# # Earlier first-iteration slots for pair transposes, routing logits, the value projection and the third root, with the first routing-bias add moved later on the vector engine

A Trainium2 kernel in raw Bass, reviewed for correctness before it was run.

## The reference

~~~python
import numpy as np
import jax
import jax.numpy as jnp
def _softmax(x, axis=-1):
    return jax.nn.softmax(x, axis=axis)
def _gelu(x):
    return jax.nn.gelu(x, approximate=True)
def _silu(x):
    return jax.nn.silu(x)
def _sigmoid(x):
    return jax.nn.sigmoid(x)
def _layernorm(x, axis=-1, eps=1e-05):
    m = jnp.mean(x, axis=axis, keepdims=True)
    v = jnp.var(x, axis=axis, keepdims=True)
    return (x - m) / jnp.sqrt(v + eps)
def _scatter_add(tgt, idx, src, axis=0):
    return tgt.at[idx].add(src)
def _segment_sum(src, seg, n):
    return jax.ops.segment_sum(src, seg, n)
kernel_name = 'mk_prb_d1_jaxref_r8_b3f696'
def setup_inputs(seed: int=0):
    np.random.seed(seed)
    _w = jnp.asarray
    def _L0_attn_setup():
        import jax, jax.numpy as jnp
        import numpy as np
        B, S, DM = (2, 256, 128)
        H, F = (16, 16)
        DH = DM // H
        EPS = 1e-09
        X_NORM = float(np.sqrt(np.sqrt(F)))
        X2_NORM = float(np.sqrt(F))
        def feature_map(x):
            x2 = (x[..., :, None] * x[..., None, :]).reshape(*x.shape[:-1], F * F)
            x2 = x2 / jnp.sqrt(jnp.asarray(2.0, x.dtype))
            ones = jnp.ones_like(x[..., :1])
            return jnp.concatenate([ones, x / X_NORM, x2 / X2_NORM], axis=-1)
        key = jax.random.key(seed)
        k0, k1, k2, k3, k4 = jax.random.split(key, 5)
        hidden_states = jax.random.normal(k0, (B, S, DM), dtype=jnp.float32)
        scale = 1.0 / np.sqrt(DM)
        Wq = jax.random.normal(k1, (DM, H * F), dtype=jnp.float32) * scale
        Wk = jax.random.normal(k2, (DM, H * F), dtype=jnp.float32) * scale
        Wv = jax.random.normal(k3, (DM, H * DH), dtype=jnp.float32) * scale
        Wo = jax.random.normal(k4, (H * DH, DM), dtype=jnp.float32) * scale
        return {'hidden_states': hidden_states, 'Wq': Wq, 'Wk': Wk, 'Wv': Wv, 'Wo': Wo}
    _L0_attn_in = _L0_attn_setup()
    def _L0_ffn_setup():
        import jax, jax.numpy as jnp
        import numpy as np
        H = 128
        I = 64
        E = 8
        K = 2
        SI = I * 2
        B, S = (2, 128)
        def _mlp(x, gw, uw, dw):
            return jax.nn.silu(x @ gw.T) * (x @ uw.T) @ dw.T
        key = jax.random.key(seed)
        ks = jax.random.split(key, 9)
        s = 0.02
        return {'x': jax.random.normal(ks[0], (B, S, H), jnp.float32), 'gate_w': jax.random.normal(ks[1], (E, H), jnp.float32) * s, 'lb_bias': jnp.zeros((E,), jnp.float32), 'expert_gate_w': jax.random.normal(ks[2], (E, I, H), jnp.float32) * s, 'expert_up_w': jax.random.normal(ks[3], (E, I, H), jnp.float32) * s, 'expert_down_w': jax.random.normal(ks[4], (E, H, I), jnp.float32) * s, 'shared_gate_w': jax.random.normal(ks[5], (SI, H), jnp.float32) * s, 'shared_up_w': jax.random.normal(ks[6], (SI, H), jnp.float32) * s, 'shared_down_w': jax.random.normal(ks[7], (H, SI), jnp.float32) * s}
    _L0_ffn_in = _L0_ffn_setup()
    _d = {'L0_attn_hidden_states': _L0_attn_in['hidden_states'], 'L0_attn_Wq': _L0_attn_in['Wq'], 'L0_attn_Wk': _L0_attn_in['Wk'], 'L0_attn_Wv': _L0_attn_in['Wv'], 'L0_attn_Wo': _L0_attn_in['Wo'], 'L0_ffn_gate_w': _L0_ffn_in['gate_w'], 'L0_ffn_lb_bias': _L0_ffn_in['lb_bias'], 'L0_ffn_expert_gate_w': _L0_ffn_in['expert_gate_w'], 'L0_ffn_expert_up_w': _L0_ffn_in['expert_up_w'], 'L0_ffn_expert_down_w': _L0_ffn_in['expert_down_w'], 'L0_ffn_shared_gate_w': _L0_ffn_in['shared_gate_w'], 'L0_ffn_shared_up_w': _L0_ffn_in['shared_up_w'], 'L0_ffn_shared_down_w': _L0_ffn_in['shared_down_w']}
    _x0 = _d['L0_attn_hidden_states']
    _d['L0_attn_hidden_states'] = jax.random.normal(jax.random.fold_in(jax.random.key(seed), 1), (16, 512, 128), dtype=_x0.dtype)
    del _x0
    return _d
def reference(L0_attn_hidden_states, L0_attn_Wq, L0_attn_Wk, L0_attn_Wv, L0_attn_Wo, L0_ffn_gate_w, L0_ffn_lb_bias, L0_ffn_expert_gate_w, L0_ffn_expert_up_w, L0_ffn_expert_down_w, L0_ffn_shared_gate_w, L0_ffn_shared_up_w, L0_ffn_shared_down_w):
    def _L0_attn_ref(hidden_states, Wq, Wk, Wv, Wo):
        import jax, jax.numpy as jnp
        import numpy as np
        B, S, DM = (2, 256, 128)
        H, F = (16, 16)
        DH = DM // H
        EPS = 1e-09
        X_NORM = float(np.sqrt(np.sqrt(F)))
        X2_NORM = float(np.sqrt(F))
        def feature_map(x):
            x2 = (x[..., :, None] * x[..., None, :]).reshape(*x.shape[:-1], F * F)
            x2 = x2 / jnp.sqrt(jnp.asarray(2.0, x.dtype))
            ones = jnp.ones_like(x[..., :1])
            return jnp.concatenate([ones, x / X_NORM, x2 / X2_NORM], axis=-1)
        b, s, _ = hidden_states.shape
        q = (hidden_states @ Wq).reshape(b, s, H, F).transpose(0, 2, 1, 3)
        k = (hidden_states @ Wk).reshape(b, s, H, F).transpose(0, 2, 1, 3)
        v = (hidden_states @ Wv).reshape(b, s, H, DH).transpose(0, 2, 1, 3)
        q = feature_map(q)
        k = feature_map(k)
        qk = jnp.einsum('bhsd,bhtd->bhst', q, k)
        qk = jnp.tril(qk)
        qkv = jnp.einsum('bhst,bhtv->bhsv', qk, v)
        denom = jnp.einsum('bhsd,bhsd->bhs', q, jnp.cumsum(k, axis=2))
        out = qkv / (denom[..., None] + EPS)
        out = out.transpose(0, 2, 1, 3).reshape(b, s, H * DH)
        return out @ Wo
    def _L0_ffn_ref(x, gate_w, lb_bias, expert_gate_w, expert_up_w, expert_down_w, shared_gate_w, shared_up_w, shared_down_w):
        import jax, jax.numpy as jnp
        import numpy as np
        H = 128
        I = 64
        E = 8
        K = 2
        SI = I * 2
        B, S = (2, 128)
        def _mlp(x, gw, uw, dw):
            return jax.nn.silu(x @ gw.T) * (x @ uw.T) @ dw.T
        b, s, h = x.shape
        xf = x.reshape(-1, h)
        logits = xf @ gate_w.T + lb_bias
        scores = jax.nn.sigmoid(logits.astype(jnp.float32))
        topw, topi = jax.lax.top_k(scores, K)
        topw = (topw / (topw.sum(-1, keepdims=True) + 1e-08)).astype(x.dtype)
        out = jnp.zeros_like(xf)
        for e in range(E):
            m = topi == e
            sel = m.any(axis=-1)
            cnt = m.sum()
            wmean = (topw * m).sum() / jnp.maximum(cnt, 1).astype(topw.dtype)
            y = _mlp(xf, expert_gate_w[e], expert_up_w[e], expert_down_w[e])
            out = out + jnp.where(sel[:, None], y * wmean, jnp.zeros((), x.dtype))
        out = out.reshape(b, s, h)
        out = out + _mlp(x, shared_gate_w, shared_up_w, shared_down_w)
        return out
    x = L0_attn_hidden_states
    xn = _layernorm(x, axis=-1)
    x = x + _L0_attn_ref(xn, L0_attn_Wq, L0_attn_Wk, L0_attn_Wv, L0_attn_Wo) + _L0_ffn_ref(xn, L0_ffn_gate_w, L0_ffn_lb_bias, L0_ffn_expert_gate_w, L0_ffn_expert_up_w, L0_ffn_expert_down_w, L0_ffn_shared_gate_w, L0_ffn_shared_up_w, L0_ffn_shared_down_w)
    return x
_drawn_inputs = setup_inputs
def setup_inputs(seed=0):
    import zlib
    import numpy as np
    out = dict(_drawn_inputs(seed))
    spreads = {'L0_ffn_lb_bias': (0.0, 0.8)}
    factors = {'L0_ffn_gate_w': 8.0,
     'L0_ffn_expert_gate_w': 8.0,
     'L0_ffn_expert_up_w': 8.0,
     'L0_ffn_expert_down_w': 8.0,
     'L0_ffn_shared_gate_w': 8.0,
     'L0_ffn_shared_up_w': 8.0,
     'L0_ffn_shared_down_w': 8.0}
    for name, (base, spread) in spreads.items():
        noise = np.random.default_rng([zlib.crc32(name.encode()), seed]).standard_normal(out[name].shape)
        drawn = base * np.exp(spread * noise) if base else spread * noise
        out[name] = jnp.asarray(drawn.astype(out[name].dtype))
    for name, factor in factors.items():
        out[name] = (out[name] * factor).astype(out[name].dtype)
    return out
~~~

## The kernel before

This version passed the check below.

Parts that the change does not touch are left out, as marked.

~~~python
import concourse.bass as bass
from concourse import mybir
from contextlib import ExitStack
NB, S, D = 16, 512, 128
H, F, DV = 16, 16, 8
E, I = 8, 64
P = 128
NC = S // P
NT = NB * NC
GROUP = 4
NG = H // GROUP
UNITS = GROUP + 1
SLOTS = NG * UNITS
OCT = 8
NOCT = H // OCT
TILES = E * I // P + 1
HID = TILES * P
PARTS = 3
Q_SLOTS = (0, 1, 2, 0, 1, 0)
K_SLOTS = (0, 0, 0, 1, 1, 2)
KROWS = F * len(Q_SLOTS)
VW = 32
LN_EPS, TOP_EPS, ATT_EPS = 1e-5, 1e-8, 1e-9
MASKS = 2 * GROUP + 1
PAIRS, QUADS, HALVES = NB // 2, NB // 4, 2
X_GROUPS = ((0, 1), (1, 4), (4, PAIRS))
PAIR_SLOT = (None, 2, 3, 4, 8, 9, 10, 11)
LOGIT_SLOT = (3, 5, 10, 12)
V_SLOT, PROJECT_SLOTS = 1, (6, 7, 13, 14)
ROOT_SLOT = 6
SEL_SLOT = 1
SIGMOID_SLOT = (8, 14)
POOL_CHUNKS = (1, 1, 1)
WQ, WK, WV = 0, H * F, 2 * H * F
GATE = WV + H * DV
UP = GATE + HID
WCOLS = UP + HID
def moe_attention_program(nc, x, w_in, w_v, w_o, w_down, w_route, route_bias, out):
    fp32, bf16, fp32r, i32 = mybir.dt.float32, mybir.dt.bfloat16, mybir.dt.float32r, mybir.dt.int32
    ALU, ACT, AX = mybir.AluOpType, mybir.ActivationFunctionType, mybir.AxisListType
    ctx = ExitStack()
    with ctx:
        def sb(name, shape, dt=fp32):
            return ctx.enter_context(nc.sbuf_tensor(name, shape, dt))
        def sem(name):
            return ctx.enter_context(nc.semaphore(name))
        def scratch(name, shape, dt=fp32):
            return nc.dram_tensor(name, shape, dt, kind="Internal").ap()
        sums_d = scratch("sums", [DV + 1, H, S])
        recip_d = scratch("recip", [H, S])
        sel_d = scratch("choices", [NB, E, S], bf16)
        xnT = sb("xnT", [P, NB * S])
        wts = sb("wts", [P, 2, UNITS, 1024])
        q_st = sb("q_stack", [KROWS, NOCT, OCT, S], bf16)
        k_st = sb("k_stack", [KROWS, NOCT, OCT, S], bf16)
        qk_parts = sb("qk_parts", [P, 2 * NOCT, PARTS, S], bf16)
        rest = sb("rest", [P, 2, S])
        w_hi, w_lo = sb("w_hi", [P, WCOLS], fp32r), sb("w_lo", [P, WCOLS], fp32r)
        wv_s, wo_s = sb("wv", [P, H * DV]), sb("wo", [P, D])
        wd_s = sb("wd", [P, TILES, D])
        wr_s, bias_s = sb("wr", [P, VW]), sb("route_bias_s", [P, E])
        xa_hi, xa_lo = sb("xa_hi", [P, S], fp32r), sb("xa_lo", [P, S], fp32r)
        xb_hi, xb_lo = sb("xb_hi", [P, S], fp32r), sb("xb_lo", [P, S], fp32r)
        xv = sb("xv", [P, S])
        vp = sb("v_padded", [P, NC, H, VW])
        raw = sb("raw_sums", [P, NG, S])
        w_raw = raw[:].rearrange("p g s -> p (g s)")[:, 0:WCOLS]
        num, rec, cum, att = sb("num", [P, S]), sb("rec", [P, S]), sb("cum", [P, S]), sb("att", [P, S])
        den, denr, count = sb("den", [P, S // OCT]), sb("denr", [P, S // OCT]), sb("count", [P, S // OCT])
        count_i = sb("count_i", [P, S // OCT], i32)
        ones = sb("ones", [P, S])
        sil = sb("sil", [P, 2, S])
        hid = sb("hid", [P, TILES, S])
        xres, y = sb("xres", [P, NC, D]), sb("y", [P, NC, D])
        ident = sb("ident", [P, P])
        sel = sb("sel", [P, NB, E, NC])
        selT = sb("selT", [P, QUADS, P], bf16)
        chosen = sb("chosen", [P, TILES - 1, S], bf16)
        logit = sb("logit", [P, NT, E])
        stat = sb("stat", [P, NT, 6])
        mean, var, rstd, tmp = (sb(n, [P, NT]) for n in ("mean", "var", "rstd", "tmp"))
        m1, m2, t1, sw = (sb(n, [P, NT]) for n in ("m1", "m2", "t1", "sw"))
        order = sb("order", [P, E])
        per_e, wmean = sb("per_e", [P, HALVES, 2, E]), sb("wmean", [P, 2, E])
        score, one1, one2, rt = (hid[:, n, :].rearrange("p (c e) -> p c e", e=E) for n in range(4))
        quad_logits = sil[:, 0, :]
        xn = [t[:].rearrange("p (c d) -> p c d", d=D) for t in (num, cum, rec, att)]
        ps_s = ctx.enter_context(nc.psum_tensor("ps_s", [P, 2, 1024], fp32))
        ps_av = ctx.enter_context(nc.psum_tensor("ps_av", [P, S], fp32))
        ps_x = [ctx.enter_context(nc.psum_tensor(f"ps_x{n}", [P, S], fp32)) for n in range(3)]
        (B_VT, B_G0, B_U0, B_G1, B_V, B_U1, B_G2, B_U2, B_G3, B_U3, B_G4, B_U4,
         B_Q0, B_K0, B_Q1, B_K1, B_OUT) = (ps_x[n % 3] for n in range(1, 18))
        B_G, B_U, B_P = (B_G0, B_G1, B_G2, B_G3, B_G4), (B_U0, B_U1, B_U2, B_U3, B_U4), (B_Q0, B_K0, B_Q1, B_K1)
        x_in = [sem(f"x_in{g}") for g in range(len(X_GROUPS))]
        wp_in, wp_hi, wp_split, xn_pool_step, xn_pool = (sem(n) for n in (
            "wp_in", "wp_hi", "wp_split", "xn_pool_step", "xn_pool"))
        wmean_copied, quad_ps, quad_ready = sem("wmean_copied"), sem("quad_ps"), sem("quad_ready")
        rstd_ready = sem("rstd_ready")
        w_in_sem, xt_ready, xn_ready, stats_step, rstd_step = (sem(n) for n in (
            "w_in_sem", "xt_ready", "xn_ready", "stats_step", "rstd_step"))
        biased = sem("biased")
        var_ready, sqrt_ready, xnT_ready, logits_ps, logits_ready = (sem(n) for n in (
            "var_ready", "sqrt_ready", "xnT_ready", "logits_ps", "logits_ready"))
        scores_e, route_step, per_e_ready, wmean_ps, wd_ready = (sem(n) for n in (
            "scores_e", "route_step", "per_e_ready", "wmean_ps", "wd_ready"))
        consts, const_step, w_split, w_split_hi, sel_ready = (sem(n) for n in (
            "consts", "const_step", "w_split", "w_split_hi", "sel_ready"))
        table_ready = sem("table_ready")
        turns = sem("turns")
        scores_ready = sem("scores_ready")
        squares_ready = sem("squares_ready")
        masked = sem("masked")
        av_ready = sem("av_ready")
        raw_ready = sem("raw_ready")
        selT_ps, selT_ready, sel_out, chosen_in, hid_masked = (sem(n) for n in (
            "selT_ps", "selT_ready", "sel_out", "chosen_in", "hid_masked"))
        vt_ps, cum_ready = sem("vt_ps"), sem("cum_ready")
        gate_ps, up_ps, silu_ready, hid_ready = sem("gate_ps"), sem("up_ps"), sem("silu_ready"), sem("hid_ready")
        v_ps, vp_ready = sem("v_ps"), sem("vp_ready")
        qk_ps, part0_ready, rest_ready, part1_ready, part2_ready = (sem(n) for n in (
            "qk_ps", "part0_ready", "rest_ready", "part1_ready", "part2_ready"))
        xb_hi_ready, xb_ready, xa_hi_ready, xa_ready, xv_ready = (sem(n) for n in (
            "xb_hi_ready", "xb_ready", "xa_hi_ready", "xa_ready", "xv_ready"))
        den_sum, recip_ready, num_sum, att_ready, out_ps, y_ready = (sem(n) for n in (
            "den_sum", "recip_ready", "num_sum", "att_ready", "out_ps", "y_ready"))
        stack_in = [sem(f"stack_in{o}") for o in range(NOCT)]
        STACK_DMAS = 2 * len(Q_SLOTS)
        xres_in, sums_out, num_in, den_in, recip_out, rec_in, y_out = (sem(n) for n in (
            "xres_in", "sums_out", "num_in", "den_in", "recip_out", "rec_in", "y_out"))
        block = ctx.enter_context(nc.Block())
        def batch_cols(b):
            return bass.ds(b * S, S) if not isinstance(b, int) else slice(b * S, b * S + S)
        def tile_bank(b, t):
            if isinstance(b, int) and b == 0:
                return ps_s[:, t // 2, (t % 2) * S:(t % 2 + 1) * S]
            return B_P[t][:]
        def group_of(k):
            return next(g for g, (k0, k1) in enumerate(X_GROUPS) if k0 <= k < k1)
        def normalised(b, by_pool):
            counts = [POOL_CHUNKS[group_of(a // 2)] for a in range(b + 1)]
            return sum(n if by_pool else NC - n for n in counts)
        def rows_of(t, b):
            return t[bass.ds(b, 1)].rearrange("a (c p) d -> p (a c) d", p=P)
        @block.sync
        def _(sp):
            for g, (k0, k1) in enumerate(X_GROUPS):
                sp.dma_start(xnT[:, 2 * k0 * S:2 * k1 * S].rearrange("p (k d) -> p k d", d=D),
                             x[2 * k0:2 * k1].rearrange("b (c p) d -> p (b c) d", p=P)).then_inc(x_in[g], 16)
                if g == 0:
                    sp.dma_start(w_raw[:, 0:GATE], w_in[:, 0:GATE]).then_inc(wp_in, 16)
            for dst, src in ((wr_s[:, 0:E], w_route), (bias_s[:], route_bias.partition_broadcast(P)),
                             (w_raw[:, GATE:WCOLS], w_in[:, GATE:WCOLS]), (wv_s[:], w_v), (wo_s[:], w_o),
                             (wd_s[:], w_down)):
                sp.dma_start(dst, src).then_inc(w_in_sem, 16)
            def stacks(b, o):
                if not isinstance(b, int) or b > 0:
                    sp.wait_ge(scores_ready, (b - 1) * SLOTS + 2 * UNITS * (o + 1))
                    sp.sem_inc(turns, 1)
                for n, (stack, slots) in enumerate(((q_st, Q_SLOTS), (k_st, K_SLOTS))):
                    tile = 2 * o + n
                    for part, ready in enumerate((part0_ready, part1_ready, part2_ready)):
                        sp.wait_ge(ready, b * 4 + tile + 1)
                        sp.sem_inc(turns, 1)
                        for r in range(len(slots)):
                            if slots[r] == part:
                                sp.dma_start(stack[r * F:(r + 1) * F, o], qk_parts[:, tile, part]).then_inc(stack_in[o], 16)
            def load_chosen(b):
                for half in range(2):
                    src = sel_d[bass.ds(b, 1)].rearrange("a (j t) s -> t a j s", t=2)[half]
                    sp.dma_start(chosen[half * I:(half + 1) * I],
                                 src.to_broadcast([I, TILES - 1, S])).then_inc(chosen_in, 16)
            def iteration(i, attend, experts, project):
                f, n = i - 1, i + 1
                if attend:
                    stacks(i, 1)
                if experts:
                    if not isinstance(f, int) or f > 0:
# ... lines 178 to 219 left out
        def _(pool):
# ... lines 221 to 281 left out
            for u in range(SLOTS):
                mask(0, u)
                for k in range(1, PAIRS):
                    if PAIR_SLOT[k] == u + 2:
                        normalise(k)
            with pool.Fori(1, NB) as i:
                iteration(i)
        @block.scalar
        def _(act):
# ... lines 291 to 344 left out
            def iteration(i, attend, experts, project):
                f, n = i - 1, i + 1
                first, final = (isinstance(i, int) and i == k for k in (0, NB))
                if final:
                    sums_out_of_psum(f, NG - 1)
                project_slots = PROJECT_SLOTS if first else (11, 12, 13, 14)
                for u in range(SLOTS):
                    if attend:
                        square(i, u)
                    if first:
                        for q, slot in enumerate(LOGIT_SLOT):
                            if u == slot:
                                quad_out(q)
                            if u == slot + 1:
                                logits_out(q)
                        if u in PAIR_SLOT:
                            transposed(PAIR_SLOT.index(u))
                        if u in SIGMOID_SLOT:
                            sigmoids(SIGMOID_SLOT.index(u))
                    if u == SEL_SLOT and isinstance(i, int) and i == 1:
                        act.wait_ge(selT_ps, 1)
# ... lines 366 to 369 left out
                    if u == 4 and experts and not final:
                        sums_out_of_psum(f, NG - 1)
                    if u == (V_SLOT if first else 4) and attend:
                        v_out(i)
                    if first and u == ROOT_SLOT:
                        root(2)
                    if attend and u in (9, 14, 19):
# ... lines 377 to 391 left out
                iteration(i, True, True, True)
            iteration(NB - 1, True, True, False)
            iteration(NB, False, True, False)
        @block.vector
        def _(dve):
            steps = {}
            def step(ins, s):
                steps[s.name] = steps.get(s.name, 0) + 1
                ins.then_inc(s, 1)
                dve.wait_ge(s, steps[s.name])
            def split_weights(cols, hi_sem, lo_sem):
                nc.vector.tensor_copy(w_hi[:, cols], w_raw[:, cols]).then_inc(hi_sem, 1)
                dve.wait_ge(hi_sem, 1)
                nc.vector.tensor_tensor(w_lo[:, cols], w_raw[:, cols], w_hi[:, cols].bitcast(fp32),
                                        ALU.subtract).then_inc(lo_sem, 1)
            def statistics(k):
                for c in range(k * 2 * NC, (k + 1) * 2 * NC):
                    nc.vector.bn_stats(stat[:, c, :], xnT[:, c * D:(c + 1) * D]).then_inc(stats_step, 1)
            def mean_and_rstd(g):
                r = slice(2 * NC * X_GROUPS[g][0], 2 * NC * X_GROUPS[g][1])
                dve.wait_ge(stats_step, r.stop)
                nc.vector.tensor_tensor(m1[:, r], stat[:, r, 1], stat[:, r, 4], ALU.subtract).then_inc(rstd_step, 1)
                nc.vector.tensor_tensor(m2[:, r], stat[:, r, 2], stat[:, r, 5], ALU.add).then_inc(rstd_step, 1)
                nc.vector.tensor_tensor(mean[:, r], stat[:, r, 1], stat[:, r, 4], ALU.add).then_inc(rstd_step, 1)
                steps[rstd_step.name] = steps.get(rstd_step.name, 0) + 3
                dve.wait_ge(rstd_step, steps[rstd_step.name])
                step(nc.vector.scalar_tensor_tensor(m1[:, r], m1[:, r], 0.25, m1[:, r], ALU.mult, ALU.mult), rstd_step)
                step(nc.vector.scalar_tensor_tensor(var[:, r], m2[:, r], 1.0 / D, m1[:, r], ALU.mult, ALU.add), rstd_step)
                nc.vector.tensor_scalar(var[:, r], var[:, r], LN_EPS, None, ALU.add).then_inc(var_ready, 1)
                step(nc.vector.tensor_scalar(mean[:, r], mean[:, r], 0.5, None, ALU.mult), rstd_step)
                dve.wait_ge(sqrt_ready, g + 1)
                step(nc.vector.reciprocal(rstd[:, r], tmp[:, r]), rstd_step)
                step(nc.vector.tensor_tensor(t1[:, r], rstd[:, r], rstd[:, r], ALU.mult), rstd_step)
                step(nc.vector.scalar_tensor_tensor(t1[:, r], t1[:, r], -0.5, var[:, r], ALU.mult, ALU.mult), rstd_step)
                nc.vector.scalar_tensor_tensor(rstd[:, r], t1[:, r], 1.5, rstd[:, r], ALU.add,
                                               ALU.mult).then_inc(rstd_ready, 1)
                dve.wait_ge(rstd_ready, g + 1)
            def normalise(k):
                if k >= 2:
                    dve.wait_ge(xt_ready, 2 * (k - 1))
                for b in (2 * k, 2 * k + 1):
                    for c in range(NC - POOL_CHUNKS[group_of(k)]):
                        row = b * NC + c
                        nc.vector.tensor_scalar(xn[b % 4][:, c, :], xnT[:, row * D:row * D + D], mean[:, row:row + 1],
                                                rstd[:, row:row + 1], ALU.subtract, ALU.mult).then_inc(xn_ready, 1)
            def split_x(b, hi, lo, hi_sem, lo_sem):
                nc.vector.tensor_scalar(hi[:], xnT[:, batch_cols(b)], 1.0, None, ALU.mult).then_inc(hi_sem, 1)
                dve.wait_ge(hi_sem, b + 1)
                nc.vector.tensor_tensor(lo[:], xnT[:, batch_cols(b)], hi[:].bitcast(fp32),
                                        ALU.subtract).then_inc(lo_sem, 1)
            def split_tile(b, t):
                r = rest[:, t % 2, :]
                dve.wait_ge(part0_ready, b * 4 + t + 1)
                if t >= 2:
                    dve.wait_ge(part2_ready, b * 4 + t - 1)
                elif not (isinstance(b, int) and b == 0):
                    dve.wait_ge(part2_ready, b * 4 + t - 1)
                nc.vector.tensor_tensor(r, tile_bank(b, t), qk_parts[:, t, 0, :], ALU.subtract).then_inc(rest_ready, 1)
                dve.wait_ge(rest_ready, b * 4 + t + 1)
                nc.vector.tensor_copy(qk_parts[:, t, 1, :], r).then_inc(part1_ready, 1)
                dve.wait_ge(part1_ready, b * 4 + t + 1)
                nc.vector.tensor_tensor(qk_parts[:, t, 2, :], r, qk_parts[:, t, 1, :],
                                        ALU.subtract).then_inc(part2_ready, 1)
            def hidden(b, j):
                dve.wait_ge(up_ps, b * TILES + j + 1)
                dve.wait_ge(silu_ready, b * TILES + j + 1)
                if j == 0 and not (isinstance(b, int) and b == 0):
                    dve.wait_ge(out_ps, b)
                nc.vector.tensor_tensor(hid[:, j, :], B_U[j][:], sil[:, j % 2, :], ALU.mult).then_inc(hid_ready, 1)
            def mask_hidden(b, j):
                if j == 0:
                    dve.wait_ge(chosen_in, b * 32 + 32)
                dve.wait_ge(hid_ready, b * TILES + j + 1)
                nc.vector.tensor_tensor(hid[:, j, :], hid[:, j, :], chosen[:, j, :], ALU.mult).then_inc(hid_masked, 1)
            def copy_xv(b):
                if not isinstance(b, int) or b > 0:
                    dve.wait_ge(v_ps, b)
                nc.vector.tensor_scalar(xv[:], xnT[:, batch_cols(b)], 1.0, None, ALU.mult).then_inc(xv_ready, 1)
            def add_route_bias(h):
                dve.wait_ge(logits_ready, (h + 1) * QUADS // HALVES)
                rows = slice(h * NT // HALVES, (h + 1) * NT // HALVES)
                nc.vector.tensor_tensor(logit[:, rows, :], logit[:, rows, :],
                                        bias_s[:].unsqueeze(1).to_broadcast([P, NT // HALVES, E]),
                                        ALU.add).then_inc(biased, 1)
            def routing(h):
                dve.wait_ge(scores_e, h + 1)
                dve.wait_ge(consts, 4)
                rows = slice(h * NT // HALVES, (h + 1) * NT // HALVES)
                wide = [P, NT // HALVES, E]
                o = order[:].unsqueeze(1).to_broadcast(wide)
                sc, first_one, second_one, r = (t[:, rows, :] for t in (score, one1, one2, rt))
                best1, best2, top = (t[:, rows] for t in (m1, m2, t1))
                def b3(t):
                    return t.unsqueeze(2).to_broadcast(wide)
                def best(m, one):
                    step(nc.vector.tensor_reduce(m, sc, AX.X, ALU.max), route_step)
                    step(nc.vector.tensor_tensor(r, sc, b3(m), ALU.is_equal), route_step)
                    step(nc.vector.tensor_tensor(r, r, o, ALU.mult), route_step)
                    step(nc.vector.tensor_reduce(top, r, AX.X, ALU.max), route_step)
                    step(nc.vector.tensor_tensor(one, r, b3(top), ALU.is_equal), route_step)
                best(best1, first_one)
                step(nc.vector.scalar_tensor_tensor(sc, first_one, -4.0, sc, ALU.mult, ALU.add), route_step)
                best(best2, second_one)
                step(nc.vector.tensor_tensor(r, first_one, second_one, ALU.add), route_step)
                nc.vector.tensor_scalar(
                    sel[:, h * NB // HALVES:(h + 1) * NB // HALVES].rearrange("p b e c -> p b c e"),
                    r.rearrange("p (b c) e -> p b c e", c=NC), 1.0, None, ALU.mult).then_inc(sel_ready, 1)
            def route_weights(h):
                rows = slice(h * NT // HALVES, (h + 1) * NT // HALVES)
                first_one, second_one, r = (t[:, rows, :] for t in (one1, one2, rt))
                best1, best2, total = (t[:, rows] for t in (m1, m2, sw))
                def b3(t):
                    return t.unsqueeze(2).to_broadcast([P, NT // HALVES, E])
                step(nc.vector.tensor_reduce(per_e[:, h, 1, :], r.rearrange("p c e -> p e c"), AX.X, ALU.add), route_step)
                step(nc.vector.scalar_tensor_tensor(total, best1, TOP_EPS, best2, ALU.add, ALU.add), route_step)
                step(nc.vector.reciprocal(total, total), route_step)
                step(nc.vector.tensor_tensor(best1, best1, total, ALU.mult), route_step)
                step(nc.vector.tensor_tensor(best2, best2, total, ALU.mult), route_step)
                step(nc.vector.tensor_tensor(first_one, first_one, b3(best1), ALU.mult), route_step)
                step(nc.vector.tensor_tensor(second_one, second_one, b3(best2), ALU.mult), route_step)
                step(nc.vector.tensor_tensor(r, first_one, second_one, ALU.add), route_step)
                nc.vector.tensor_reduce(per_e[:, h, 0, :], r.rearrange("p c e -> p e c"), AX.X,
                                        ALU.add).then_inc(per_e_ready, 1)
            def mean_weights():
                dve.wait_ge(wmean_ps, 1)
                nc.vector.tensor_copy(wmean[:], B_Q1[:, 0:2 * E].rearrange("p (a e) -> p a e", a=2)).then_inc(wmean_copied, 1)
                dve.wait_ge(wmean_copied, 1)
                step(nc.vector.tensor_scalar(wmean[:, 1, :], wmean[:, 1, :], 1.0, None, ALU.max), route_step)
                step(nc.vector.reciprocal(wmean[:, 1, :], wmean[:, 1, :]), route_step)
                step(nc.vector.tensor_tensor(wmean[:, 0, :], wmean[:, 0, :], wmean[:, 1, :], ALU.mult), route_step)
            def weigh_down():
                dve.wait_ge(w_in_sem, 16 * 6)
                for e in range(E):
                    r = slice(I * (e % 2), I * (e % 2) + I)
                    nc.vector.tensor_scalar(wd_s[r, e // 2, :], wd_s[r, e // 2, :], wmean[r, 0, e:e + 1], None,
                                            ALU.mult).then_inc(wd_ready, 1)
            def token_counts():
                dve.wait_ge(consts, 4)
                step(nc.vector.tensor_single_scalar(count_i[:], count_i[:], S - 1, ALU.bitwise_and), route_step)
                step(nc.vector.tensor_copy(count[:], count_i[:]), route_step)
                step(nc.vector.tensor_scalar(count[:], count[:], 1.0, None, ALU.add), route_step)
            def prepare_group(g):
                dve.wait_ge(x_in[g], 16)
                for k in range(*X_GROUPS[g]):
                    statistics(k)
                if g == 2:
                    add_route_bias(0)
                mean_and_rstd(g)
                for k in range(*X_GROUPS[g]):
                    normalise(k)
                    if g == 2 and k - X_GROUPS[2][0] < 2:
                        split_tile(1, k - X_GROUPS[2][0])
            def iteration(i, attend, experts, project):
                f, n = i - 1, i + 1
                second = isinstance(i, int) and i == 1
                if project and experts:
                    dve.wait_ge(qk_ps, n * 4)
                    split_x(n, xb_hi, xb_lo, xb_hi_ready, xb_ready)
                if experts:
                    dve.wait_ge(vt_ps, f + 1)
                    nc.vector.tensor_tensor_scan(cum[:], ones[:], B_VT[:], 0.0, ALU.mult, ALU.add).then_inc(cum_ready, 1)
                    for j in range(TILES - 1):
                        if second and j < HALVES:
                            route_weights(j)
                        hidden(f, j)
                        if j > 0:
                            mask_hidden(f, j - 1)
                    dve.wait_ge(den_in, f * 16 + 16)
                    if not isinstance(f, int) or f > 0:
                        dve.wait_ge(recip_out, f * 16)
                    nc.vector.scalar_tensor_tensor(den[:], den[:], 2 * ATT_EPS, count[:], ALU.add,
                                                   ALU.add).then_inc(den_sum, 1)
                    dve.wait_ge(den_sum, f + 1)
                    nc.vector.reciprocal(denr[:], den[:]).then_inc(recip_ready, 1)
                    hidden(f, TILES - 1)
                    mask_hidden(f, TILES - 2)
                if attend and experts:
                    dve.wait_ge(up_ps, f * TILES + TILES)
                    split_x(i, xa_hi, xa_lo, xa_hi_ready, xa_ready)
                if not experts:
                    prepare_group(2)
                    routing(0)
                    add_route_bias(1)
                    split_tile(1, 2)
                    split_tile(1, 3)
                    routing(1)
                if project and experts:
                    split_tile(n, 0)
                    if second:
                        mean_weights()
                    if second:
                        weigh_down()
                    split_tile(n, 1)
                if experts:
                    dve.wait_ge(num_in, f * 16 + 16)
                    dve.wait_ge(cum_ready, f + 1)
                    nc.vector.tensor_tensor(cum[:], num[:], cum[:], ALU.add).then_inc(num_sum, 1)
                    dve.wait_ge(num_sum, f + 1)
                    dve.wait_ge(rec_in, f * 16 + 16)
                    if not isinstance(f, int) or f > 0:
                        dve.wait_ge(out_ps, f)
                    nc.vector.tensor_tensor(att[:], cum[:], rec[:], ALU.mult).then_inc(att_ready, 1)
                if project:
                    if experts:
                        split_tile(n, 2)
                        split_tile(n, 3)
                    copy_xv(n)
                if experts:
                    dve.wait_ge(out_ps, f + 1)
                    dve.wait_ge(xres_in, f * 16 + 16)
                    if not isinstance(f, int) or f > 0:
                        dve.wait_ge(y_out, f * 16)
                    nc.vector.tensor_tensor(y[:], B_OUT[:].rearrange("p (c d) -> p c d", d=D), xres[:],
                                            ALU.add).then_inc(y_ready, 1)
            dve.wait_ge(x_in[0], 16)
            statistics(0)
            mean_and_rstd(0)
            normalise(0)
            dve.wait_ge(wp_in, 16)
            split_weights(slice(0, GATE), wp_hi, wp_split)
            dve.wait_ge(xnT_ready, 1)
            split_x(0, xb_hi, xb_lo, xb_hi_ready, xb_ready)
            copy_xv(0)
            token_counts()
            for t in range(4):
                split_tile(0, t)
            prepare_group(1)
            iteration(0, True, False, True)
            iteration(1, True, True, True)
            with dve.Fori(2, NB - 1) as i:
                iteration(i, True, True, True)
            iteration(NB - 1, True, True, False)
            iteration(NB, False, True, False)
        @block.tensor
        def _(pe):
            pe.wait_ge(consts, 4)
            def transpose_pair(k):
                if k >= 1:
                    pe.wait_ge(xnT_ready, 2 * k)
                for b in (2 * k, 2 * k + 1):
                    pe.wait_ge(xn_ready, normalised(b, False))
                    pe.wait_ge(xn_pool, normalised(b, True))
                    for c in range(NC):
                        last = nc.tensor.transpose(ps_x[b % 2][:, c * P:(c + 1) * P], xn[b % 4][:, c, :], ident[:])
                    last.then_inc(xt_ready, 1)
            def routing_logits(q):
                pe.wait_ge(xnT_ready, 4 * q + 4)
                if q == 0:
                    pe.wait_ge(w_in_sem, 16 * 6)
                else:
                    pe.wait_ge(logits_ready, q)
                for j in range(4):
                    last = nc.tensor.matmul(ps_x[2][32 * j:32 * j + VW, :], wr_s[:], xnT[:, batch_cols(4 * q + j)],
                                            start=True, stop=True)
                last.then_inc(quad_ps, 1)
            def transpose_logits(q):
                pe.wait_ge(quad_ready, q + 1)
                for c in range(NC):
                    last = nc.tensor.transpose(ps_x[2][:, c * P:(c + 1) * P], quad_logits[:, c * P:(c + 1) * P], ident[:])
                last.then_inc(logits_ps, 1)
            def three(bank, col, hi, lo, stop=True):
                nc.tensor.matmul(bank, w_hi[:, col:col + P], hi[:], start=True, stop=False)
                nc.tensor.matmul(bank, w_lo[:, col:col + P], hi[:], start=False, stop=False)
                return nc.tensor.matmul(bank, w_hi[:, col:col + P], lo[:], start=False, stop=stop)
            def project_tile(b, t):
                o, n = divmod(t, 2)
                col = (WQ, WK)[n] + o * P
                three(tile_bank(b, t), col, xb_hi, xb_lo).then_inc(qk_ps, 1)
            def scores(b, u):
                g, j = divmod(u, UNITS)
                o = g // 2
                if not (isinstance(b, int) and b == 0 and u < 2):
                    pe.wait_ge(squares_ready, b * SLOTS + u - 1)
                if u % (2 * UNITS) == 0:
                    pe.wait_ge(stack_in[o], b * (16 * STACK_DMAS) + 16 * STACK_DMAS)
                def chunk(head, key, dst):
                    h = head % OCT
                    return nc.tensor.matmul(dst, k_st[:, o, h, key * P:(key + 1) * P],
                                            q_st[:, o, h, key * P:S], start=True, stop=True)
                ps = ps_s[:, u % 2, :]
                if j < GROUP:
                    chunk(g * GROUP + j, 0, ps[:, 0:512])
                    chunk(g * GROUP + j, 1, ps[:, 512:896])
                    last = chunk(g * GROUP + j, 3, ps[:, 896:1024])
                else:
                    for jj in range(GROUP):
                        last = chunk(g * GROUP + jj, 2, ps[:, jj * 256:(jj + 1) * 256])
                last.then_inc(scores_ready, 1)
            AV = ((0, 0, 512), (1, 512, 896), (3, 896, 1024), (2, None, None))
            def weighted(b, g, n):
                key, lo, hi = AV[n]
                if n == 0:
                    pe.wait_ge(masked, b * (NG * MASKS) + (g + 1) * MASKS)
                    if not (isinstance(b, int) and b == 0 and g == 0):
                        pe.wait_ge(raw_ready, b * NG + g)
                    if g == 0:
                        pe.wait_ge(vp_ready, b + 1)
                for j in range(GROUP):
# ... lines 690 to 710 left out
            def iteration(i, attend, experts, project):
                f, n = i - 1, i + 1
                first, second, final = (isinstance(i, int) and i == k for k in (0, 1, NB))
                project_slots = PROJECT_SLOTS if first else (11, 12, 13, 14)
                if final:
                    for j in range(GROUP):
                        weighted(f, NG - 1, j)
                for u in range(SLOTS):
# ... lines 719 to 741 left out
                    if first:
                        for q, slot in enumerate(LOGIT_SLOT):
                            if u == slot:
                                if q == 0:
# ... lines 746 to 749 left out
                            if u == slot + 1:
                                transpose_logits(q)
                        if u in PAIR_SLOT:
                            if PAIR_SLOT.index(u) == X_GROUPS[2][0]:
                                pe.wait_ge(rest_ready, 4 + 1)
                            transpose_pair(PAIR_SLOT.index(u))
                    if u == (V_SLOT if first else 4) and attend:
                        if not first:
                            pe.wait_ge(silu_ready, f * TILES + 1)
# ... lines 759 to 872 left out
def kernel(**inputs):
# ... lines 874 to 879 left out
    for name, a in _layouts(inputs).items():
        a = _np.ascontiguousarray(a)
        arrays[f"in_{name}"] = a
        args.append(nc.dram_tensor(f"in_{name}", a.shape, _mybir.dt.from_np(a.dtype), kind="ExternalInput").ap())
    out = nc.dram_tensor("out", (NB, S, D), _mybir.dt.float32, kind="ExternalOutput").ap()
# ... lines 885 to 888 left out
~~~

## The change

The change retimes the work folded into the first attention iteration. The value projection, the transposes of pairs 1 to 3, the first two routing-logit quads and the third root each move one slot earlier, so that the engines start on them sooner. The first routing-bias add moves behind the normalising of the last input group, and the first sigmoid moves to slot 12 to match. The vector engine can then produce normalised rows without waiting for logits.

~~~diff
--- before.py
+++ after.py
@@ -23,14 +23,14 @@
 LN_EPS, TOP_EPS, ATT_EPS = 1e-5, 1e-8, 1e-9
 MASKS = 2 * GROUP + 1
 PAIRS, QUADS, HALVES = NB // 2, NB // 4, 2
 X_GROUPS = ((0, 1), (1, 4), (4, PAIRS))
-PAIR_SLOT = (None, 2, 3, 4, 8, 9, 10, 11)
-LOGIT_SLOT = (3, 5, 10, 12)
-V_SLOT, PROJECT_SLOTS = 1, (6, 7, 13, 14)
-ROOT_SLOT = 6
+PAIR_SLOT = (None, 1, 2, 3, 8, 9, 10, 11)
+LOGIT_SLOT = (2, 4, 10, 12)
+V_SLOT, PROJECT_SLOTS = 0, (6, 7, 13, 14)
+ROOT_SLOT = 5
 SEL_SLOT = 1
-SIGMOID_SLOT = (8, 14)
+SIGMOID_SLOT = (12, 14)
 POOL_CHUNKS = (1, 1, 1)
 WQ, WK, WV = 0, H * F, 2 * H * F
 GATE = WV + H * DV
 UP = GATE + HID
@@ -533,15 +533,15 @@
             def prepare_group(g):
                 dve.wait_ge(x_in[g], 16)
                 for k in range(*X_GROUPS[g]):
                     statistics(k)
-                if g == 2:
-                    add_route_bias(0)
                 mean_and_rstd(g)
                 for k in range(*X_GROUPS[g]):
                     normalise(k)
                     if g == 2 and k - X_GROUPS[2][0] < 2:
                         split_tile(1, k - X_GROUPS[2][0])
+                if g == 2:
+                    add_route_bias(0)
             def iteration(i, attend, experts, project):
                 f, n = i - 1, i + 1
                 second = isinstance(i, int) and i == 1
                 if project and experts:
~~~

## The check

The check is the build for the chip, then a run in the instruction-level simulator with its race detector on. The run must end, and the outputs must be finite and agree with the reference within bounds. The ways it can end:

A. it passes
B. a data race: two accesses to the same memory (SBUF, PSUM or DRAM) that nothing orders, a PSUM bank conflict among them
C. a semaphore race: a wait that different increments can meet, or an increment or clear that is not ordered with a wait and can change what the wait sees
D. deadlock or hang: instructions wait on each other for ever, whether the build finds the cycle, the simulator stops, or the run times out
E. NaN or inf turns up in an output or on the way
F. wrong values: finite, but they differ from the reference by more than the check allows
G. a read of memory that was never written or still holds another tile's data, or an access out of bounds
H. the build refuses the kernel: no space, an operand or instruction that the hardware rules do not allow, or a check of the builder such as low-precision accumulation
I. the chip stops the program with an error

## The review, before the run

**Pool's share of the normalising (least trusted).** Each batch has four chunks. The vector engine writes `NC - POOL_CHUNKS[...]` = 3 of them and Pool writes the last. Pool's calls come from an unchanged loop: `for u in range(SLOTS): mask(0, u)`, then `for k in range(1, PAIRS): if PAIR_SLOT[k] == u + 2: normalise(k)`.

- Before, the slots 2, 3, 4, 8, 9, 10, 11 gave u = 0, 1, 2, 6, 7, 8, 9, so every pair had one call.
- Now `PAIR_SLOT[1]` is 1, which needs u = -1. That u never occurs, so Pool never normalises pair 1.
- The omitted Pool lines cannot supply the call. They did not change, and in the passing version the loop already made it, so a second one would have shifted the counts.

**Counts of `xn_pool`.** `transpose_pair` waits `pe.wait_ge(xn_pool, normalised(b, True))`, which is b + 1. Pool should raise it to 16 and now can reach at most 14. Pair 7 waits for 15 and 16, so no schedule ends. The stall comes much earlier, and its place depends on Pool's hidden `normalise`:

- Its internal `xn_pool_step` wait may use an absolute count. `normalise(2)` then waits for increments that pair 1 should have given. `xn_pool` stays at 2 while the tensor engine wants 3 at slot 1.
- It may count its own calls instead. `normalise(2)` (u = 0) raises `xn_pool` to 4, and pair 1's waits for 3 and 4 pass on pair 2's increments. The transpose then reads chunk 3 of `rec` and `att`, which nothing visible has written. `normalise(3)` (u = 1) gives 6 and lets pair 2 through. Pair 3, at slot 3, wants 7.
- The next Pool call is `normalise(4)` at u = 6, behind `mask(0, 6)`. That needs scores the tensor engine issues only after slot 3, so the two wait on each other.

Both paths end in a cycle. The second may show NaN from unwritten SBUF first, if the simulator stops on it.

**Other moved slots, taken alone.**

- `routing_logits(q)` waits `xnT_ready >= 4q+4`. Pairs at slots 1, 3, 9 and 11 come before logits at 2, 4, 10 and 12. The order is consistent.
- `ps_x[2]` holds `B_V`, the logits and `B_K0`. The value projection at slot 0 still precedes logits at 2. The logit transposes of the first two quads end at slot 5, before the tile-1 projection at slot 7. The waits there are partly hidden, but the relative order is kept.
- `ps_x[0]` and `ps_x[1]` alternate by batch. `transpose_pair` waits `xnT_ready >= 2*k`, so a bank is drained before it is used again.
- `root(2)` at slot 5 needs `var_ready` from group 2. The vector engine gets there after `normalise(3)`, which needs only `xt_ready` 4 from slot 1. This would be sound if slot 1 completed.
- `add_route_bias(0)` now follows `normalise(7)`, which waits for `xt_ready` 12, pair 5 at slot 9. The first sigmoid at slot 12 comes after that. Slot 12 closes no cycle.
- `add_route_bias(1)` follows `routing(0)` and needs `logits_ready` 4, from slot 13. The second sigmoid at 14 is consistent.
- `xn[b % 4]` reuse is guarded on the vector engine by `dve.wait_ge(xt_ready, 2 * (k - 1))`.

**Shapes, dtypes, numerics.** No operand, layout or arithmetic changes. `logit` rows for the two halves are disjoint, so the later bias add does not overlap the later quads.

**Conclusion.** The two-slot lead in Pool's loop requires every entry of `PAIR_SLOT` to be at least 2, and the new table breaks that. The remaining doubt is whether an unwritten read is reported before the stall.

A 0.03, B 0.03, C 0.02, D 0.67, E 0.10, F 0.02, G 0.11, H 0.01, I 0.01

Forecast: D

## The result

The version produced NaN or inf.

~~~text
NonfiniteError: ps_x0 has 16384 nan elements, 25%
~~~

## The repair

A later version passed the same check. Against the failing version:

~~~diff
--- before.py
+++ after.py
@@ -18,24 +18,24 @@
 PARTS = 3
 Q_SLOTS = (0, 1, 2, 0, 1, 0)
 K_SLOTS = (0, 0, 0, 1, 1, 2)
 KROWS = F * len(Q_SLOTS)
 VW = 32
 LN_EPS, TOP_EPS, ATT_EPS = 1e-5, 1e-8, 1e-9
 MASKS = 2 * GROUP + 1
 PAIRS, QUADS, HALVES = NB // 2, NB // 4, 2
 X_GROUPS = ((0, 1), (1, 4), (4, PAIRS))
-PAIR_SLOT = (None, 1, 2, 3, 8, 9, 10, 11)
-LOGIT_SLOT = (2, 4, 10, 12)
-V_SLOT, PROJECT_SLOTS = 0, (6, 7, 13, 14)
+PAIR_SLOT = (None, 2, 3, 4, 7, 8, 9, 10)
+LOGIT_SLOT = (3, 5, 9, 11)
+V_SLOT, PROJECT_SLOTS = 1, (6, 7, 12, 13)
 ROOT_SLOT = 5
 SEL_SLOT = 1
-SIGMOID_SLOT = (12, 14)
+SIGMOID_SLOT = (11, 13)
 POOL_CHUNKS = (1, 1, 1)
 WQ, WK, WV = 0, H * F, 2 * H * F
 GATE = WV + H * DV
 UP = GATE + HID
 WCOLS = UP + HID
 def moe_attention_program(nc, x, w_in, w_v, w_o, w_down, w_route, route_bias, out):
     fp32, bf16, fp32r, i32 = mybir.dt.float32, mybir.dt.bfloat16, mybir.dt.float32r, mybir.dt.int32
     ALU, ACT, AX = mybir.AluOpType, mybir.ActivationFunctionType, mybir.AxisListType
     ctx = ExitStack()
~~~

## Why

**The fault.** Pool normalises the last chunk of each batch. Its loop was not changed:

`for u in range(SLOTS):`
`if PAIR_SLOT[k] == u + 2:`
`normalise(k)`

The change set `PAIR_SLOT = (None, 1, 2, 3, 8, 9, 10, 11)`. Pair 1 now needs u = -1, which `range(SLOTS)` never gives, so Pool skips `normalise(1)`. Before, `PAIR_SLOT[1]` was 2 and pair 1 ran at u = 0.

**How NaN comes about.**

- Pair 1 is batches 2 and 3. They live in `xn[b % 4]`, which is `rec` and `att`. The vector engine writes chunks 0 to 2 of each, from `range(NC - POOL_CHUNKS[group_of(k)])`. Chunk 3 is Pool's and stays unwritten, and the simulator fills unwritten memory with NaN.
- `transpose_pair(1)` waits `pe.wait_ge(xn_pool, normalised(b, True))`, which is 3 for batch 2. Pair 0 gave 2. The next Pool call is now `normalise(2)`, at u = 0. Its increments for batches 4 and 5 take `xn_pool` to 3 and 4, so pair 1's waits pass on another pair's increments.
- The tensor engine transposes batch 2 into `ps_x[b % 2]`, which is `ps_x0`. That bank is [128, 512], or 65,536 elements. One chunk of 128 by 128 is 16,384 of them, 25 percent. This is exactly the message. Batch 3 would go to `ps_x1` next.

The counting wait proves how many chunks Pool has done. It does not prove which ones.

**What would follow, not run.** `normalise(3)` at u = 1 takes `xn_pool` to 6. In tensor-engine order, pair 3's transpose at slot 3, which waits for 7, comes before the scores of slot 6. In Pool's order, `mask(0, 6)` comes before `normalise(4)`. The tensor engine would wait for Pool's increment, and Pool for scores behind that wait. In any case Pool could reach at most 14, and pair 7 wants 16.

**The repair.** `PAIR_SLOT = (None, 2, 3, 4, 7, 8, 9, 10)` gives u = 0, 1, 2, 5, 6, 7, 8. Every pair gets one call, in order, and the counts name the right chunks again. This is a cure: the missing write is made.

The first two entries of `LOGIT_SLOT = (3, 5, 9, 11)` must follow. Inside a slot the logits come before the pair transpose in the tensor engine's code. Logits left at slot 2 would wait for `xnT_ready` 4 ahead of pair 1's transpose at slot 2. Slot 4 would do the same with pair 3.

The later entries of `PAIR_SLOT` and `LOGIT_SLOT`, `PROJECT_SLOTS` and `SIGMOID_SLOT` move the tail one slot earlier and have nothing to do with this fault. `V_SLOT` going back to 1 plays no part in the chain above. `ROOT_SLOT = 5` and the later `add_route_bias(0)` stay, so neither was the fault.

**Not settled.** The body of Pool's `normalise` is left out. That its counts are not absolute is inferred from the tensor engine having passed the wait. No run tests the `PAIR_SLOT` change alone.

## On a chip

Yes: `transpose_pair(1)` would take whatever bytes lie in chunk 3 of `rec` and `att`, not necessarily NaN. By the counts in the code the program would then hang, since Pool can raise `xn_pool` only to 14 while pair 7 waits for 16. This rests on the code; the Trainium skill's "Debugging Trainium Hangs" lists unsatisfiable semaphore waits among the usual causes of a hang.

## The review in hindsight

The review named the cause: "`PAIR_SLOT[1]` is 1, which needs u = -1", with Pool never normalising pair 1. It also described the path that happened, in which "pair 1's waits for 3 and 4 pass on pair 2's increments" and the transpose reads an unwritten chunk. It still chose D.

The step that went wrong is resting the forecast on "Both paths end in a cycle." The question was what fails first, not where each path ends. In its own second path the unwritten chunk is transposed at slot 1, while the stall is at slot 3. In the simulator the unwritten chunk holds NaN, the transpose moved it into `ps_x0`, and the check for finite values stopped there, so that path gives NaN before any hang. The review reduced this to "may show NaN from unwritten SBUF first" and left E at 0.10.

Which path holds depended on the left-out body of Pool's `normalise`, so D could not be excluded. But the two paths deserved comparable weight, and the second should have gone mostly to E. The visible code does not decide between them, because it has both styles: the vector engine's `step` counts its own calls, while `split_x` waits for the absolute count `b + 1`.

Nothing in the repair contradicts the readings of the logit, root and sigmoid slots: it keeps `ROOT_SLOT = 5` and the moved bias add, though not the same logit and sigmoid slots.

## What to carry to other kernels

When a schedule table changes, find every loop that reads it, on every engine, and work out the index each entry needs. A lead such as `u + 2` sets a smallest legal entry, and one below it drops the work without an error. A skipped producer behind a counting semaphore need not stall its consumer at once, because the next producer's increments can satisfy the wait and an unwritten buffer is read first. When forecasting, order the symptoms in time before choosing among them.
